# A change to a kernel

A Trainium2 kernel in Tile for eight cores. Each change is traced through the code before it is run; then its result is given, and at the end why.

## The inputs

From the reference program:

~~~python
kernel_name = 'mk_prb_d1_jaxref_r8_5d4ddb'
_drawn_inputs = setup_float32
def setup_float32(seed: int=0):
    np.random.seed(seed)
    _w = jnp.asarray
    def _L0_attn_setup():
        import jax, jax.numpy as jnp
        import numpy as np
        B, S, D = (2, 256, 128)
        H, DH = (16, 64)
        SCALE = DH ** (-0.5)
        key = jax.random.key(0)
        ks = jax.random.split(key, 5)
        def w(k, shape):
            return jax.random.normal(k, shape, dtype=jnp.float32) * 0.02
        return {'x': jax.random.normal(ks[0], (B, S, D), dtype=jnp.float32), 'Wq': w(ks[1], (D, H * DH)), 'Wk': w(ks[2], (D, H * DH)), 'Wv': w(ks[3], (D, H * DH)), 'Wo': w(ks[4], (H * DH, D)), 'bo': jnp.zeros((D,), dtype=jnp.float32)}
    _L0_attn_in = _L0_attn_setup()
    def _L0_ffn_setup():
        import jax, jax.numpy as jnp
        import numpy as np
        B, T, D, E = (4, 128, 128, 8)
        HD = 4 * D
        key = jax.random.key(0)
        k1, k2, k3, k4 = jax.random.split(key, 4)
        std = 0.5 * D ** (-0.5)
        bound = 3.0 ** 0.5 * std
        x = jax.random.normal(k1, (B, T, D), dtype=jnp.float32)
        router_w = jax.random.normal(k2, (E, D), dtype=jnp.float32) * 0.02
        expert_fc = jax.random.uniform(k3, (E, D, HD), dtype=jnp.float32, minval=-bound, maxval=bound)
        expert_proj = jax.random.normal(k4, (E, D, HD), dtype=jnp.float32) * 0.02
        return {'x': x, 'router_w': router_w, 'expert_fc': expert_fc, 'expert_proj': expert_proj}
    _L0_ffn_in = _L0_ffn_setup()
    _d = {'L0_attn_x': _L0_attn_in['x'], 'L0_attn_Wq': _L0_attn_in['Wq'], 'L0_attn_Wk': _L0_attn_in['Wk'], 'L0_attn_Wv': _L0_attn_in['Wv'], 'L0_attn_Wo': _L0_attn_in['Wo'], 'L0_attn_bo': _L0_attn_in['bo'], 'L0_ffn_router_w': _L0_ffn_in['router_w'], 'L0_ffn_expert_fc': _L0_ffn_in['expert_fc'], 'L0_ffn_expert_proj': _L0_ffn_in['expert_proj']}
    _x0 = _d['L0_attn_x']
    _d['L0_attn_x'] = jax.random.normal(jax.random.fold_in(jax.random.key(0), 1), (1, 2048, 128), dtype=_x0.dtype)
    del _x0
    return _d
def setup_float32(seed=0):
    import zlib
    import numpy as np
    out = dict(_drawn_inputs(seed))
    spreads = {'L0_attn_bo': (0.0, 0.316)}
    factors = {'L0_attn_Wq': 8.0, 'L0_attn_Wk': 8.0, 'L0_attn_Wv': 8.0, 'L0_attn_Wo': 8.0}
    for name, (base, spread) in spreads.items():
        noise = np.random.default_rng([zlib.crc32(name.encode()), seed]).standard_normal(out[name].shape)
        drawn = base * np.exp(spread * noise) if base else spread * noise
        out[name] = jnp.asarray(drawn.astype(out[name].dtype))
    for name, factor in factors.items():
        out[name] = (out[name] * factor).astype(out[name].dtype)
    return out
def setup_inputs():
    return {k: jnp.asarray(v).astype(jnp.bfloat16) for k, v in setup_float32(0).items()}
~~~

## The kernel

This version passes the check below.

~~~python
from contextlib import ExitStack
import concourse.bass as bass
from concourse import mybir
from concourse.masks import make_identity
BF = mybir.dt.bfloat16
F32 = mybir.dt.float32
ALU = mybir.AluOpType
ACTF = mybir.ActivationFunctionType
AX = mybir.AxisListType
ENG = mybir.EngineType
CORES = ("core_a", "core_b", "hbm")
GROUP = [list(range(8))]
LIMIT = 64.0
def input_shard_spec():
    return {
        "L0_attn_x": (None, CORES, None),
        "L0_attn_Wq": (None, CORES),
        "L0_attn_Wk": (None, CORES),
        "L0_attn_Wv": (None, CORES),
        "L0_ffn_expert_proj": (CORES, None, None),
    }
def sync_dep(tc, later, earlier, why):
    tc.add_manual_dep(later.ins, earlier.ins.name,
                      mybir.DependencyInfo(mybir.DependencyClass.Sync, mybir.DependencyReason.DATA), reason=why)
def kernel(tc, ins, outs):
    nc = tc.nc
    out = outs[0]
    x, wq, wk, wv = (ins["L0_attn_" + n] for n in ("x", "Wq", "Wk", "Wv"))
    wo, bo = ins["L0_attn_Wo"], ins["L0_attn_bo"]
    rw, fc, proj = (ins["L0_ffn_" + n] for n in ("router_w", "expert_fc", "expert_proj"))
    with tc.sbuf_pool(name="const", bufs=1) as cp, tc.sbuf_pool(name="work", bufs=2) as wp, \
            tc.sbuf_pool(name="pp", bufs=9) as pp, \
            tc.psum_pool(name="ps", bufs=2) as ps, tc.psum_pool(name="pb", bufs=2) as pb, tc.psum_pool(name="pa", bufs=1) as pa, \
            tc.manual_schedule(engines={ENG.PE, ENG.Activation, ENG.DVE, ENG.SP, ENG.Pool}), ExitStack() as stack:
        def C(shape, dt, name):
            return cp.tile(shape, dt, name=name)
        def S():
            return ps.tile([128, 2, 512], F32, name="S", tag="S")
        def B(dt=F32):
            return pb.tile([128, 512 if dt == F32 else 1024], dt, name="B", tag="B")
        exchange = []
        def post(key, last, dst, src, **pattern):
            cc, sems, shared = exchange[-1]
            if key not in shared:
                shared[key] = [next(sems), 0, []]
            entry = shared[key]
            entry[1] += cc.remote_dma_broadcast_einops(dst, src, remote_sem=entry[0], **pattern)
            entry[2].append(dst)
            if last:
                cc.wait_inc(entry[0], entry[1], acquire=entry[2])
        def gather(key, dst, src, last=True):
            post(key, last, dst, src, repeat="R p f -> S p R f")
        def alltoall(key, dst, src, last=True):
            post(key, last, dst, src, rearrange="R p S f -> S p R f")
        xt = [C([128, 128], BF, f"xt{t}") for t in range(2)]
        wk_s, wq_s, wv_s = C([128, 128], BF, "wk_s"), C([128, 128], BF, "wq_s"), C([128, 128], BF, "wv_s")
        nc.sync.dma_start(out=xt[0][:], in_=x[0, 0:128])
        nc.gpsimd.dma_start(out=wk_s[:], in_=wk[:, :])
        nc.sync.dma_start(out=xt[1][:], in_=x[0, 128:256])
        nc.sync.dma_start(out=wq_s[:], in_=wq[:, :])
        nc.sync.dma_start(out=wv_s[:], in_=wv[:, :])
        rw_s = C([8, 128], BF, "rw_s")
        nc.sync.dma_start(out=rw_s[:], in_=rw[:, :])
        pj_s = C([128, 512], BF, "pj_s")
        nc.sync.dma_start(out=pj_s[:], in_=proj[0])
        eps = C([128, 1], F32, "eps")
        nc.vector.memset(eps[:], 1e-5)
        warm = wp.tile([128, 1], F32, name="warm")
        nc.scalar.activation(warm[:], eps[:], ACTF.Sqrt)
        acc = [pa.tile([128, 512], F32, name=f"acc{i}") for i in range(2)]
        zero = C([128, 512], BF, "zero")
        nc.vector.memset(zero[:], 0.0)
        def spin(n, w=512):
            for _ in range(n):
                nc.tensor.matmul(acc[1][:, 0:w], lhsT=zero[:, 0:128], rhs=zero[:, 0:w], start=True, stop=True)
        spin(6)
        ident = C([128, 128], BF, "ident")
        make_identity(nc, ident[:])
        ones = C([128, 128], BF, "ones")
        nc.gpsimd.memset(ones[:], 1.0)
        iota8 = C([128, 8], F32, "iota8")
        nc.gpsimd.iota(iota8[:], pattern=[[1, 8]], base=0, channel_multiplier=0,
                       allow_small_or_imprecise_dtypes=True)
        v1 = C([128, 16, 2, 65], BF, "v1")
        nc.gpsimd.memset(v1[:, :, :, 64:65], 1.0)
        xall = [C([128, 8, 32 * nb], BF, f"xall{g}") for g, nb in enumerate((1, 3, 4))]
        pjt = C([128, 8, 512], BF, "pjt")
        kT = C([128, 2048], BF, "kT")
        qT = C([128, 8, 256], BF, "qT")
        otr = [C([128, 8, 128], BF, f"otr{t}") for t in range(2)]
        yall = [C([128, 8, 128], BF, f"yall{t}") for t in range(2)]
        accf = C([128, 2, 128], F32, "accf")
        og = [C([128, 8, 64 if u else 128], BF, f"og{u}") for u in range(3)]
        rest = C([128, 2, 8, 32], BF, "rest")
        ksq, qsq = C([128, 2048], BF, "ksq"), C([128, 2048], BF, "qsq")
        big = C([128, 4], BF, "big")
        y7 = [C([128, 128], BF, f"y7{u}") for u in range(3)]
        bigs = C([128, 8, 4], BF, "bigs")
        heads = C([128, 2], BF, "heads")
        unsafe = C([1, 1], mybir.dt.int32, "unsafe")
        mask = C([128, 2, 8], F32, "mask")
        xown = C([128, 2, 128], BF, "xown")
        shared = xall + [pjt, otr[0], otr[1], yall[0], yall[1], og[0], og[1], og[2], rest, bigs]
        cc = stack.enter_context(tc.collective(replica_groups=GROUP, shared_outs=[t[:] for t in shared], sems=7))
        exchange.append((cc, iter(cc.sems), {}))
        mvs, sds, xtp, evac = [], [], [], []
        raw = ps.tile([128, 2, 1024], BF, name="raw", tag="S")
        for t in range(2):
            nc.tensor.transpose(raw[:, 0, t * 128:(t + 1) * 128], xt[t][:], ident[:])
        for t in range(2):
            st = wp.tile([128, 6], F32, name="st")
            mv = C([128, 2], F32, f"mv{t}")
            nc.vector.bn_stats(out=st[:], in_=xt[t][:])
            nc.vector.bn_aggr(out=mv[:], in_=st[:])
            sd = wp.tile([128, 1], F32, name="sd")
            nc.scalar.activation(sd[:], mv[:, 1:2], ACTF.Sqrt, bias=eps[:])
            sds.append(sd)
            mvs.append(mv)
        xfirst = C([128, 32], BF, "xfirst")
        for t in range(2):
            xn = wp.tile([128, 128], BF, name="xn")
            rstd = wp.tile([128, 1], F32, name="rstd")
            nc.vector.reciprocal(rstd[:], sds[t][:])
            nc.vector.tensor_scalar(out=xn[:], in0=xt[t][:], scalar1=mvs[t][:, 0:1], scalar2=rstd[:],
                                    op0=ALU.subtract, op1=ALU.mult)
            xtp.append(B(BF))
            if t == 0:
                nc.tensor.transpose(xtp[0][:, 0:32], xn[0:32], ident[0:32, 0:32])
                nc.tensor.transpose(raw[:, 1, 0:128], xn[:], ident[:])
            else:
                nc.tensor.transpose(xtp[1][:, 0:128], xn[:], ident[:])
        nc.vector.tensor_copy(xfirst[:], xtp[0][:, 0:32])
        evac.append(nc.vector.tensor_copy(xown[:, 0], raw[:, 1, 0:128]))
        nc.tensor.transpose(raw[:, 0, 256:264], rw_s[:], ident[0:8, 0:8])
        evac.append(nc.vector.tensor_copy(xown[:, 1], xtp[1][:, 0:128]))
        nc.scalar.activation(warm[:], eps[:], ACTF.Exp)
        xraw = C([128, 264], BF, "xraw")
        nc.vector.tensor_copy(xraw[:], raw[:, 0, 0:264])
        bo_b = C([128, 128], BF, "bo_b")
        wo_s = C([128, 8, 128], BF, "wo_s")
        fc_s = [C([128, 2, 512], BF, f"fc_s{i}") for i in range(4)]
        for c in range(4):
            nc.tensor.matmul(acc[0][:, c * 128:(c + 1) * 128], lhsT=pj_s[:, c * 128:(c + 1) * 128], rhs=ident[:],
                             start=(c == 0), stop=True, skip_group_check=True)
        pjo = C([128, 512], BF, "pjo")
        gather("x0", xall[0][:], xfirst[:])
        gather("x1", xall[1][:], xown[:, 0, 32:128])
        gather("x2", xall[2][:], xown[:, 1])
        late = [nc.sync.dma_start(out=fc_s[i][:], in_=fc[2 * i:2 * i + 2].rearrange("e d h -> d e h")) for i in range(4)]
        late.append(nc.gpsimd.dma_start(out=bo_b[:], in_=bo[:].unsqueeze(0).broadcast_to([128, 128])))
        late.append(nc.sync.dma_start(out=wo_s[:], in_=wo.rearrange("(r p) d -> p r d", p=128)))
        for d in late:
            sync_dep(tc, d, evac[1], "the exchange of the tokens goes first on the DMA engines")
        nc.gpsimd.memset(heads[:], 0.0)
        nc.gpsimd.memset(heads[0:64, 0:1], 1.0)
        nc.gpsimd.memset(heads[64:128, 1:2], 1.0)
        lgs = C([128, 3, 8], F32, "lgs")
        def routing_mm():
            lg = B()
            for t in range(3):
                nc.tensor.matmul(lg[:, t * 8:t * 8 + 8], lhsT=xraw[:, t * 128:(t + 1) * 128] if t < 2 else ones[:],
                                 rhs=xraw[:, 256:264], start=(t == 0), stop=True, skip_group_check=True)
            nc.vector.tensor_copy(lgs[:].rearrange("p t e -> p (t e)"), lg[:, 0:24])
        mx8 = C([128, 2, 8], F32, "mx8")
        ix8 = C([128, 2, 8], mybir.dt.uint32, "ix8")
        ixf = C([128, 2], F32, "ixf")
        off = C([128, 2, 8], F32, "off")
        def routing_mean():
            for t in range(2):
                nc.gpsimd.tensor_scalar(out=off[:, t], in0=lgs[:, 2], scalar1=mvs[t][:, 0:1], scalar2=None, op0=ALU.mult)
            nc.gpsimd.tensor_tensor(lgs[:, 0:2], lgs[:, 0:2], off[:], op=ALU.subtract)
        def routing():
            for t in range(2):
                nc.vector.max(out=mx8[:, t], in_=lgs[:, t])
                nc.vector.max_index(out=ix8[:, t], in_max=mx8[:, t], in_values=lgs[:, t])
        def masks():
            nc.gpsimd.tensor_copy(ixf[:], ix8[:, :, 0])
            for t in range(2):
                nc.gpsimd.tensor_scalar(out=mask[:, t], in0=iota8[:], scalar1=ixf[:, t:t + 1], scalar2=None,
                                        op0=ALU.is_equal)
        def residual_start():
            for t in range(2):
                nc.gpsimd.tensor_tensor(accf[:, t], xt[t][:], bo_b[:], op=ALU.add)
        def square(dst, src):
            nc.gpsimd.tensor_tensor(dst, src, src, op=ALU.mult)
        def block(b):
            g, i = (0, 0) if b < 1 else (1, b - 1) if b < 4 else (2, b - 4)
            return xall[g][:, :, 32 * i:32 * i + 32]
        def keys(k, nk):
            g, i = (0, k) if k < 2 else (1, k - 2) if k < 8 else (2, k - 8)
            return xall[g][:].rearrange("p r f -> p (r f)")[:, i * 128:(i + nk) * 128]
        def q_mm(dst, j):
            nc.tensor.matmul(dst, lhsT=wq_s[:], rhs=block(j),
                             start=True, stop=True, skip_group_check=True)
        def q_one(j):
            s = B()
            q_mm(s[:, 0:256], j)
            nc.vector.tensor_copy(qT[:, j], s[:, 0:256])
        def q_two(j):
            s = B()
            q_mm(s[:, 0:256], j)
            q_mm(s[:, 256:512], j + 1)
            nc.vector.tensor_copy(qT[:, j:j + 2].rearrange("p j q -> p (j q)"), s[:])
        def k_mm(dst, k0, nk):
            nc.tensor.matmul(dst, lhsT=wk_s[:], rhs=keys(k0, nk), start=True, stop=True, skip_group_check=True)
        def k_copy(src, k0, nk):
            nc.vector.tensor_copy(kT[:, k0 * 128:(k0 + nk) * 128], src)
        def k_four(s, k0):
            k_mm(s[:], k0, 4)
            k_copy(s[:], k0, 4)
        def v_four(s, k0):
            for i in range(4):
                k = k0 + i
                nc.tensor.matmul(s[:, i * 128:(i + 1) * 128], lhsT=keys(k, 1), rhs=wv_s[:],
                                 start=(i == 0), stop=True, skip_group_check=True)
            nc.vector.tensor_copy(v1[:, k0:k0 + 4, :, 0:64], s[:].rearrange("p (k h d) -> p k h d", k=4, h=2))
        LAST = [(0, 128, 4 * i, 4) for i in range(4)] + [(q, 64, k, 8) for q in (128, 192) for k in (0, 8)]
        sS, pS = {}, {}
        def QK(n):
            j, kk = n // 8, n % 8
            s = sS[n] = S()
            q0, nq, k0, ni = (0, 256, 2 * kk, 2) if j < 7 else LAST[kk]
            for i in range(ni):
                k = k0 + i
                for h in range(2):
                    hs = slice(64 * h, 64 * h + 64)
                    nc.tensor.matmul(s[:, h, i * nq:(i + 1) * nq], lhsT=kT[hs, k * 128:(k + 1) * 128],
                                     rhs=qT[hs, j, q0:q0 + nq], start=(i == 0), stop=True, skip_group_check=True)
        def EXP(n):
            p = pS[n] = pp.tile([128, 2, 512], BF, name="p")
            nc.scalar.activation(p[:], sS.pop(n)[:], ACTF.Exp, scale=0.125)
        def PV(n):
            j, kk = n // 8, n % 8
            p = pS.pop(n)
            if j == 7:
                q0, nq, k0, ni = LAST[kk]
                for i in range(ni):
                    k = k0 + i
                    for h in range(2):
                        if nq == 128:
                            o, start = acc[0][:, h * 65:h * 65 + 65], k == 0 and h == 0
                        else:
                            o, start = acc[q0 == 128][64 * h:64 * h + 64, 0:65], k == 0
                        nc.tensor.matmul(o, lhsT=p[:, h, i * nq:(i + 1) * nq], rhs=v1[:, k, h, :], start=start, stop=(k == 15),
                                         skip_group_check=True)
                return
            for i in range(2):
                k = kk * 2 + i
                for h in range(2):
                    for u in range(2):
                        c = (h * 2 + u) * 65
                        for rb in range(2):
                            rs = slice(64 * rb, 64 * rb + 64)
                            nc.tensor.matmul(acc[rb][:, c:c + 65],
                                             lhsT=p[rs, h, i * 256 + u * 128:i * 256 + (u + 1) * 128],
                                             rhs=v1[rs, k, h, :],
                                             start=(k == 0 and h == 0 and u == 0), stop=(k == 15),
                                             skip_group_check=True)
        ons = {}
        def normalise(j):
            on = ons[j] = wp.tile([128, 2, 2, 64], BF, name="on")
            rl = wp.tile([128, 4, 1], F32, name="rl")
            half = wp.tile([128, 260], F32, name="half")
            nc.vector.tensor_copy(half[:], acc[0][:, 0:260])
            osum = wp.tile([128, 4, 65], F32, name="osum")
            nc.vector.tensor_tensor(osum[:].rearrange("p a b -> p (a b)"), acc[1][:, 0:260], half[:], op=ALU.add)
            nc.vector.reciprocal(rl[:], osum[:, :, 64:65])
            nc.vector.tensor_tensor(on[:].rearrange("p u h d -> p h u d"),
                                    osum[:, :, 0:64].rearrange("p (h u) d -> p h u d", h=2),
                                    rl[:].rearrange("p (h u) o -> p h u o", h=2).broadcast_to([128, 2, 2, 64]),
                                    op=ALU.mult)
        def normalise_last(u):
            if u == 0:
                on = wp.tile([128, 2, 64], BF, name="on7")
                rl = wp.tile([128, 2, 1], F32, name="rl7")
                src = acc[0][:, 0:130].rearrange("p (h d) -> p h d", d=65)
                nc.vector.reciprocal(rl[:], src[:, :, 64:65])
                nc.vector.tensor_tensor(on[:], src[:, :, 0:64], rl[:].broadcast_to([128, 2, 64]), op=ALU.mult)
            else:
                on = wp.tile([128, 64], BF, name="on8")
                rl = wp.tile([128, 1], F32, name="rl8")
                nc.vector.reciprocal(rl[:], acc[u == 1][:, 64:65])
                nc.vector.tensor_scalar(out=on[:], in0=acc[u == 1][:, 0:64], scalar1=rl[:], scalar2=None, op0=ALU.mult)
            ons[u] = on[:]
        def turn(on):
            s = B()
            nc.tensor.matmul(s[:, 0:128], lhsT=on.rearrange("p h d -> p (h d)"), rhs=ident[:], start=True, stop=True)
            ot = wp.tile([128, 128], BF, name="ot7")
            nc.vector.tensor_copy(ot[:], s[:, 0:128])
            return ot
        def send_last(u):
            on = ons.pop(u)
            if u == 0:
                gather("og0", og[0][:], turn(on)[:])
                return
            s = B()
            for h in range(2):
                hs = slice(64 * h, 64 * h + 64)
                nc.tensor.matmul(s[hs, 0:64], lhsT=on[hs], rhs=ident[hs, hs], start=True, stop=True, skip_group_check=True)
            ot = wp.tile([128, 64], BF, name="ot8")
            nc.vector.tensor_copy(ot[:], s[:, 0:64])
            gather(f"og{u}", og[u][:], ot[:])
        hl = C([128, 2, 128], BF, "hl")
        def split():
            nc.vector.tensor_copy(hl[:, 0], accf[:, 1])
            nc.vector.tensor_tensor(hl[:, 1], accf[:, 1], hl[:, 0], op=ALU.subtract)
        def residual():
            s = B()
            for i in range(2):
                nc.tensor.matmul(s[:, 32 * i:32 * i + 32], lhsT=hl[:, i], rhs=ident[:, 96:128], start=(i == 0), stop=True,
                                 skip_group_check=True)
            rt = wp.tile([128, 64], BF, name="rt")
            nc.vector.tensor_copy(rt[:], s[:, 0:64])
            for i in range(2):
                gather("rest", rest[:, i], rt[:, 32 * i:32 * i + 32], last=(i == 1))
        ys = {}
        PIECES = ((0, 4), (4, 6), (6, 8))
        def output_last(u, r0=0, r1=8):
            if r0 == 0:
                ys[u] = acc[1] if u == 0 else ps.tile([128, 1024 if u == 2 else 512], F32, name="So", tag="S")
            s = ys[u]
            lo, hi = PIECES[u]
            n = 32 * (hi - lo)
            parts = ((slice(0, n), 0, slice(0, 128)),) if u < 2 else \
                ((slice(0, 64), 0, slice(0, 64)), (slice(64, 128), 512, slice(64, 128)))
            for i in range(2 if r0 == 0 else 0):
                for rows, at0, cols in parts:
                    nc.tensor.matmul(s[rows, at0:at0 + cols.stop - cols.start], lhsT=rest[:, i, lo:hi].rearrange("p r f -> p (r f)"),
                                     rhs=ident[:, cols], start=(i == 0), stop=False, skip_group_check=True)
            for r in range(r0, r1):
                for rows, at0, cols in parts:
                    nc.tensor.matmul(s[rows, at0:at0 + cols.stop - cols.start], lhsT=og[u][:, r], rhs=wo_s[:, r, cols],
                                     start=False, stop=(r == 7), skip_group_check=True)
        def store_last(u):
            lo, hi = PIECES[u]
            s, y = ys.pop(u), y7[u]
            to = out[0].rearrange("(r t p) d -> r t p d", t=2, p=128)[lo:hi, 1, 96:128]
            if u < 2:
                n = 32 * (hi - lo)
                nc.vector.tensor_copy(y[0:n], s[0:n, 0:128])
                (nc.sync, nc.gpsimd)[u].dma_start(out=to, in_=y[0:n])
            else:
                left = nc.vector.tensor_copy(y[0:64, 0:64], s[0:64, 0:64])
                right = nc.scalar.copy(y[0:64, 64:128], s[64:128, 512:576])
                tc.declare_no_dep(right.ins, left.ins, reason="the two halves of the columns are apart")
                d = nc.sync.dma_start(out=to, in_=y[0:64])
                for half in (left, right):
                    sync_dep(tc, d, half, "the store takes both halves")
        def norms(src, c):
            s = B()
            for i in range(16):
                nc.tensor.matmul(s[:, 2 * i:2 * i + 2], lhsT=src[:, i * 128:(i + 1) * 128], rhs=heads[:],
                                 start=(i == 0), stop=True, skip_group_check=True)
            nc.vector.tensor_reduce(out=big[:, c:c + 2], in_=s[:, 0:32].rearrange("p (i h) -> p h i", h=2), axis=AX.X, op=ALU.max)
        top = C([32, 1], BF, "top")
        def norms_max():
            s = B()
            nc.tensor.matmul(s[0:32, 0:128], lhsT=bigs[:].rearrange("p r c -> p (r c)"), rhs=ident[:], start=True, stop=True)
            nc.vector.tensor_reduce(out=top[:], in_=s[0:32, 0:128], axis=AX.X, op=ALU.max)
        def norms_flag():
            s = B()
            nc.tensor.matmul(s[0:1, 0:32], lhsT=top[:], rhs=ident[0:32, 0:32], start=True, stop=True)
            tops = wp.tile([1, 8, 4], F32, name="tops")
            nc.vector.tensor_copy(tops[:].rearrange("p r c -> p (r c)"), s[0:1, 0:32])
            nc.vector.tensor_tensor(tops[:, :, 0:2], tops[:, :, 0:2], tops[:, :, 2:4], op=ALU.mult)
            most = wp.tile([1, 1], F32, name="most")
            nc.vector.tensor_reduce(out=most[:], in_=tops[:, :, 0:2], axis=AX.XY, op=ALU.max)
            nc.vector.tensor_scalar(out=unsafe[:], in0=most[:], scalar1=float((8 * LIMIT) ** 2), scalar2=None, op0=ALU.is_gt)
        onall = C([128, 32, 64], BF, "onall")
        headf = C([128, 2], F32, "headf")
        def guarded():
            nc.vector.tensor_copy(headf[:], heads[:])
            with tc.For_i(0, 2) as h:
                mine = wp.tile([128, 1], F32, name="mine")
                nc.vector.tensor_copy(mine[:], headf[:, bass.ds(h, 1)])
                vh = wp.tile([128, 16, 64], BF, name="vh")
                nc.vector.tensor_copy(vh[:].rearrange("p k d -> p k () d"), v1[:, :, bass.ds(h, 1), 0:64])
                with tc.For_i(0, 16) as i:
                    qc = wp.tile([128, 128], BF, name="qc")
                    nc.vector.tensor_scalar(out=qc[:], in0=qT[:].rearrange("p j q -> p (j q)")[:, bass.ds(i * 128, 128)],
                                            scalar1=mine[:], scalar2=None, op0=ALU.mult)
                    ss = [S(), S()]
                    for c in range(4):
                        nc.tensor.matmul(ss[c // 2][:, c % 2], lhsT=qc[:], rhs=kT[:, c * 512:(c + 1) * 512], start=True, stop=True)
                    mx = wp.tile([128, 2], F32, name="mx")
                    for c in range(2):
                        nc.vector.tensor_reduce(out=mx[:, c:c + 1], in_=ss[c][:].rearrange("p b f -> p (b f)"), axis=AX.X, op=ALU.max)
                    nm = wp.tile([128, 1], F32, name="nm")
                    nc.vector.tensor_tensor(nm[:], mx[:, 0:1], mx[:, 1:2], op=ALU.max)
                    nc.vector.tensor_scalar_mul(nm[:], nm[:], -0.125)
                    pg = wp.tile([128, 2, 1024], BF, name="pg")
                    ls = wp.tile([128, 2], F32, name="ls")
                    for c in range(2):
                        nc.scalar.activation(pg[:, c], ss[c][:].rearrange("p b f -> p (b f)"), ACTF.Exp, bias=nm[:],
                                             scale=0.125, accum_out=ls[:, c:c + 1])
                    rg = wp.tile([128, 1], F32, name="rg")
                    nc.vector.tensor_tensor(rg[:], ls[:, 0:1], ls[:, 1:2], op=ALU.add)
                    nc.vector.reciprocal(rg[:], rg[:])
                    pt = wp.tile([128, 16, 128], BF, name="pt")
                    for c in range(2):
                        tp = B(BF)
                        for k in range(8):
                            nc.tensor.transpose(tp[:, k * 128:(k + 1) * 128], pg[:, c, k * 128:(k + 1) * 128], ident[:])
                        nc.vector.tensor_copy(pt[:, 8 * c:8 * c + 8].rearrange("p c f -> p (c f)"), tp[:])
                    for k in range(16):
                        nc.tensor.matmul(acc[0][:, 0:64], lhsT=pt[:, k], rhs=vh[:, k], start=(k == 0), stop=(k == 15))
                    nc.vector.tensor_scalar(out=onall[:, bass.ds(i * 2 + h, 1)].rearrange("p o d -> p (o d)"), in0=acc[0][:, 0:64],
                                            scalar1=rg[:], scalar2=None, op0=ALU.mult)
        hqs, hrs = {}, {}
        def expert_h(e, b):
            s = B()
            for c in range(2):
                nc.tensor.matmul(s[:, c * 256:(c + 1) * 256],
                                 lhsT=fc_s[e // 2][:, e % 2, (2 * b + c) * 128:(2 * b + c + 1) * 128],
                                 rhs=xown[:].rearrange("p t f -> p (t f)"), start=(c == 0), stop=True, skip_group_check=True)
            hr = pp.tile([128, 512], BF, name="hr", bufs=4)
            nc.vector.tensor_scalar_max(hr[:], s[:], 0.0)
            if b == 0:
                hqs[e] = wp.tile([128, 4, 256], BF, name="hq")
            nc.gpsimd.tensor_tensor(hqs[e][:, 2 * b:2 * b + 2].rearrange("p c f -> p (c f)"), hr[:], hr[:], op=ALU.mult)
        def expert_o(e):
            s = B()
            hq = hqs.pop(e)
            for t in range(2):
                for c in range(4):
                    nc.tensor.matmul(s[:, t * 128:(t + 1) * 128], lhsT=hq[:, c, t * 128:(t + 1) * 128],
                                     rhs=pjt[:, e, c * 128:(c + 1) * 128], start=(t == 0 and c == 0), stop=(c == 3),
                                     skip_group_check=True)
            for t in range(2):
                nc.vector.scalar_tensor_tensor(out=accf[:, t], in0=s[:, t * 128:(t + 1) * 128],
                                               scalar=mask[:, t, e:e + 1], in1=accf[:, t], op0=ALU.mult, op1=ALU.add)
        def send(j):
            on = ons.pop(j)
            ot = wp.tile([128, 8, 32], BF, name="ot")
            s = B()
            for u in range(2):
                nc.tensor.matmul(s[:, u * 128:(u + 1) * 128], lhsT=on[:, u].rearrange("p h d -> p (h d)"),
                                 rhs=ident[:], start=(u == 0), stop=True, skip_group_check=True)
            nc.vector.tensor_copy(ot[:].rearrange("p r f -> p (r f)"), s[:, 0:256])
            alltoall("o" + "0000112"[j], otr[j // 4][:, :, 32 * (j % 4):32 * (j % 4) + 32], ot[:], last=j in (3, 5, 6))
        def output(t, lo, hi, key, last=True):
            output_add(output_mm(t, hi), t, lo, hi, key, last)
        def output_mm(t, hi, s=None, r0=0, r1=8):
            s = s or B()
            for r in range(r0, r1):
                nc.tensor.matmul(s[0:hi, 0:128], lhsT=otr[t][:, r, 0:hi], rhs=wo_s[:, r], start=(r == 0), stop=(r == 7))
            return s
        def output_add(s, t, lo, hi, key, last=True):
            y = wp.tile([128, 128], BF, name="y")
            nc.vector.tensor_tensor(y[lo:hi], s[lo:hi, 0:128], accf[lo:hi, t], op=ALU.add)
            gather(key, yall[t][lo:hi], y[lo:hi], last=last)
        def store(t, lo, hi, queue):
            queue.dma_start(out=out[0].rearrange("(r t p) d -> t p r d", t=2, p=128)[t, lo:hi], in_=yall[t][lo:hi])
        s = B()
        s1 = B()
        k_mm(s1[:, 0:256], 0, 2)
        q_mm(s[:, 0:256], 0)
        nc.scalar.copy(qT[:, 0], s[:, 0:256])
        nc.scalar.copy(pjo[:], acc[0][:])
        gather("pj", pjt[:], pjo[:])
        k_copy(s1[:, 0:256], 0, 2)
        k_mm(acc[1][:], 2, 4)
        QK(0)
        k_mm(acc[0][:, 0:256], 6, 2)
        k_copy(acc[1][:, 0:256], 2, 2)
        QK(1)
        k_copy(acc[1][:, 256:512], 4, 2)
        k_copy(acc[0][:, 0:256], 6, 2)
        events = {}
        def at(n, f, *a):
            events.setdefault(n, []).append(lambda: f(*a))
        at(0, lambda: k_four(B(), 8))
        at(1, lambda: k_four(B(), 12))
        at(2, lambda: v_four(acc[0], 0))
        at(2, lambda: v_four(acc[1], 4))
        at(3, lambda: v_four(B(), 8))
        at(3, lambda: v_four(B(), 12))
        at(5, q_one, 1)
        at(7, residual_start)
        at(7, routing_mm)
        at(7, routing_mean)
        at(12, routing)
        at(12, masks)
        for i, n in enumerate((16, 17, 18, 19)):
            at(n, lambda i=i: square(ksq[:, i * 512:(i + 1) * 512], kT[:, i * 512:(i + 1) * 512]))
        for i, n in enumerate((26, 27, 33, 49)):
            at(n, lambda i=i: square(qsq[:, i * 512:(i + 1) * 512], qT[:, 2 * i:2 * i + 2].rearrange("p j q -> p (j q)")))
        for j in range(7):
            at(8 * j + 8, normalise, j)
            at(8 * j + 11, send, j)
        at(7, q_one, 2)
        at(19, q_two, 3)
        for e, n in enumerate((9, 13, 21, 23, 29, 37, 39, 45)):
            at(n, expert_h, e, 0)
            at(n, expert_h, e, 1)
        for e, n in enumerate((15, 17, 25, 31, 33, 41, 47, 49)):
            at(n, expert_o, e)
        at(27, q_two, 5)
        at(43, q_one, 7)
        at(35, norms, ksq, 0)
        at(51, norms, qsq, 2)
        at(51, lambda: gather("big", bigs[:], big[:]))
        at(54, split)
        at(58, residual)
        at(53, output, 0, 0, 128, "y0", False)
        at(55, output, 1, 0, 64, "y0")
        at(55, store, 0, 0, 128, nc.sync)
        at(55, store, 1, 0, 64, nc.sync)
        at(57, norms_max)
        at(59, norms_flag)
        at(60, normalise_last, 0)
        at(61, send_last, 0)
        at(62, normalise_last, 1)
        late_y = []
        at(62, lambda: late_y.append(output_mm(1, 96, None, 0, 4)))
        at(63, send_last, 1)
        at(64, normalise_last, 2)
        at(64, lambda: output_mm(1, 96, late_y[0], 4, 8))
        at(64, lambda: output_add(late_y[0], 1, 64, 96, "y1"))
        at(64, output_last, 0, 0, 2)
        at(64, send_last, 2)
        at(64, store, 1, 64, 96, nc.scalar)
        at(64, output_last, 0, 2, 8)
        at(64, store_last, 0)
        at(64, output_last, 1)
        at(64, store_last, 1)
        at(64, output_last, 2)
        at(64, store_last, 2)
        pv_at = {0: 4, 1: 5, 2: 5, 3: 6, 4: 6, 5: 7, 6: 8, 7: 8}
        for n in range(9, 56, 2):
            pv_at[n - 1] = n + 1
        for j in range(1, 8):
            pv_at[8 * j] = 8 * j + 2
        for n in range(64 + 1):
            if 0 < n and n + 1 < 64:
                QK(n + 1)
            if n < 64:
                EXP(n)
            if n == 52:
                stack.close()
                cc = stack.enter_context(tc.collective(replica_groups=GROUP, shared_outs=[t[:] for t in [otr[1], rest] + yall + og], sems=7))
                exchange.append((cc, iter(cc.sems), {}))
            for i in range(64):
                if pv_at.get(i, i + 1) == n:
                    PV(i)
            for ev in events.get(n, ()):
                ev()
            if n == 62:
                flag = nc.values_load(unsafe[0:1, 0:1], min_val=0, max_val=1)
        stack.close()
        with tc.If(flag != 0):
            with tc.collective(replica_groups=GROUP, shared_outs=[t[:] for t in otr + yall + og], sems=7) as cc:
                exchange.append((cc, iter(cc.sems), {}))
                guarded()
                for j in range(7):
                    ons[j] = onall[:, 4 * j:4 * j + 4].rearrange("p (u h) d -> p u h d", u=2)
                    send(j)
                for u in range(2):
                    ot = turn(onall[:, 28 + 2 * u:30 + 2 * u])
                    if u == 0:
                        gather("og0", og[0][:], ot[:])
                    else:
                        for i in range(2):
                            gather(f"og{i + 1}", og[i + 1][:], ot[:, 64 * i:64 * i + 64])
                output(0, 0, 128, "y0", False)
                output(1, 0, 96, "y0")
                store(0, 0, 128, nc.sync)
                store(1, 0, 96, nc.sync)
                for u in range(3):
                    output_last(u)
                    store_last(u)
~~~

## The check

Each version is built for the chip and then run in the instruction-level simulator with its race detector on. The run must end, and the outputs must be finite and agree with the reference within bounds. A version can fail by a data race, a semaphore race, a deadlock, NaN or inf, wrong values, a read of memory that it has not written, or a refusal by the build. The simulator fills memory that was never written with NaN and refuses most reads of bytes that still belong to an earlier tile. Tile gives a tile its slot at its first write; tiles of one tag take their slots in the order in which the code first writes them, while other ready work may be reordered; a deadlock over slots is found when the kernel is built.

## Change 1, to the kernel above

~~~diff
--- before.py
+++ after.py
@@ -66,7 +66,7 @@
         eps = C([128, 1], F32, "eps")
         nc.vector.memset(eps[:], 1e-5)
         warm = wp.tile([128, 1], F32, name="warm")
-        nc.scalar.activation(warm[:], eps[:], ACTF.Sqrt)
+        nc.scalar.activation(warm[:], eps[:], ACTF.Exp)
         acc = [pa.tile([128, 512], F32, name=f"acc{i}") for i in range(2)]
         zero = C([128, 512], BF, "zero")
         nc.vector.memset(zero[:], 0.0)
@@ -78,6 +78,8 @@
         make_identity(nc, ident[:])
         ones = C([128, 128], BF, "ones")
         nc.gpsimd.memset(ones[:], 1.0)
+        mhalf = C([128, 1], F32, "mhalf")
+        nc.gpsimd.memset(mhalf[:], -0.5)
         iota8 = C([128, 8], F32, "iota8")
         nc.gpsimd.iota(iota8[:], pattern=[[1, 8]], base=0, channel_multiplier=0,
                        allow_small_or_imprecise_dtypes=True)
@@ -103,7 +105,7 @@
         shared = xall + [pjt, otr[0], otr[1], yall[0], yall[1], og[0], og[1], og[2], rest, bigs]
         cc = stack.enter_context(tc.collective(replica_groups=GROUP, shared_outs=[t[:] for t in shared], sems=7))
         exchange.append((cc, iter(cc.sems), {}))
-        mvs, sds, xtp, evac = [], [], [], []
+        mvs, rstds, xtp, evac = [], [], [], []
         raw = ps.tile([128, 2, 1024], BF, name="raw", tag="S")
         for t in range(2):
             nc.tensor.transpose(raw[:, 0, t * 128:(t + 1) * 128], xt[t][:], ident[:])
@@ -112,16 +114,15 @@
             mv = C([128, 2], F32, f"mv{t}")
             nc.vector.bn_stats(out=st[:], in_=xt[t][:])
             nc.vector.bn_aggr(out=mv[:], in_=st[:])
-            sd = wp.tile([128, 1], F32, name="sd")
-            nc.scalar.activation(sd[:], mv[:, 1:2], ACTF.Sqrt, bias=eps[:])
-            sds.append(sd)
+            rstd = wp.tile([128, 1], F32, name="rstd")
+            nc.gpsimd.tensor_scalar(out=rstd[:], in0=mv[:, 1:2], scalar1=1e-5, scalar2=None, op0=ALU.add)
+            nc.gpsimd.tensor_tensor(rstd[:], rstd[:], mhalf[:], op=ALU.pow)
+            rstds.append(rstd)
             mvs.append(mv)
         xfirst = C([128, 32], BF, "xfirst")
         for t in range(2):
             xn = wp.tile([128, 128], BF, name="xn")
-            rstd = wp.tile([128, 1], F32, name="rstd")
-            nc.vector.reciprocal(rstd[:], sds[t][:])
-            nc.vector.tensor_scalar(out=xn[:], in0=xt[t][:], scalar1=mvs[t][:, 0:1], scalar2=rstd[:],
+            nc.vector.tensor_scalar(out=xn[:], in0=xt[t][:], scalar1=mvs[t][:, 0:1], scalar2=rstds[t][:],
                                     op0=ALU.subtract, op1=ALU.mult)
             xtp.append(B(BF))
             if t == 0:
@@ -133,7 +134,6 @@
         evac.append(nc.vector.tensor_copy(xown[:, 0], raw[:, 1, 0:128]))
         nc.tensor.transpose(raw[:, 0, 256:264], rw_s[:], ident[0:8, 0:8])
         evac.append(nc.vector.tensor_copy(xown[:, 1], xtp[1][:, 0:128]))
-        nc.scalar.activation(warm[:], eps[:], ACTF.Exp)
         xraw = C([128, 264], BF, "xraw")
         nc.vector.tensor_copy(xraw[:], raw[:, 0, 0:264])
         bo_b = C([128, 128], BF, "bo_b")
~~~

### Trace

1. The diff, hunk by hunk.
   - Hunk 1: the first `nc.scalar.activation(warm[:], eps[:], …)` takes `ACTF.Exp` in place of `ACTF.Sqrt`. It touches `warm` (pool `work`, tag `warm`) and `eps`.
   - Hunk 2: new constant `mhalf`, [128, 1] fp32 in `const`, memset to -0.5 on Pool, between the `ones` memset and `iota8`.
   - Hunk 3: the Python list `sds` becomes `rstds`.
   - Hunk 4: the ScalarE `Sqrt` into `sd` goes. `rstd` (tag `rstd`, `work`, bufs=2) is now made in the statistics loop and written by two Pool instructions: add 1e-5, then `pow` with `mhalf`, in place.
   - Hunk 5: the VectorE `reciprocal` goes, and `tensor_scalar` takes `scalar2=rstds[t][:]`.
   - Hunk 6: the later `Exp` into `warm` goes.
   No PSUM bank, explicit semaphore or collective buffer is altered.

2. Hunk 1 and hunk 6, `warm`. The writer is now a single `nc.scalar.activation(warm[:], eps[:], ACTF.Exp)`. It reads `eps`, written just above by `nc.vector.memset(eps[:], 1e-5)`. Does anything read `warm`? No printed line does, in either version; it serves only to bring the table in. Does removing the second write remove a wait that another instruction used? The second write came after the evacuation copies in program order, but it read only `eps`, and nothing depended on `warm`. The remaining ScalarE work in the main path is `EXP`, `nc.scalar.copy` and a `nc.scalar` DMA. The Trainium skill, in "ScalarE: Activation LUTs", says copy is a filler function in every table set, and that the compiler places a load before each activation that needs one. A missing set is therefore not a danger here. `eps` now has one reader, which comes after its memset.

3. Hunk 2, `mhalf`. Who writes its bytes before the first read? `nc.gpsimd.memset(mhalf[:], -0.5)` covers all 128 partitions and the one column. The readers are the two `pow` instructions, later on the same Pool queue. Each Q7 core serves partitions 16k to 16k+15 of both instructions, and operands start at partition 0 in both, so no core reads another core's partitions. Tile also tracks this dependency. The space is one small constant, and the tag `sd` disappears; the change is too small to sum.

4. Hunk 4, slots of `rstd`. The pool `work` has bufs=2. t=0: `rstd` is first written by the Pool add and takes slot 0. t=1: the second `rstd` takes slot 1. Both are alive until the second loop reads them: `rstds[0]` at t=0 and `rstds[1]` at t=1. Is a third tile of that tag made? Every other tile has another tag: `rl`, `rl7`, `rl8`, `rg`, `rt`. Two tiles in two slots need no release, so no wait for a slot can arise. Before, the tag `sd` carried two live tiles in the same manner. The name is given explicitly, and the allocation line is now in the first loop only, so there is no duplicate.

5. The values of `rstd`, by hand. `bn_aggr` writes `mv[:, 0:1]` as the mean and `mv[:, 1:2]` as the variance, as the old `Sqrt` line and the unchanged `scalar1=mvs[t][:, 0:1]` use them. Pool add: variance + 1e-5. Pool pow: (variance + 1e-5)^(-0.5). Old: 1 / sqrt(variance + 1e-5). They are the same quantity. For a token of 128 normal values the variance is near 1, so `rstd` is near 1. Could the base be zero or negative, giving NaN? A variance is non-negative and 1e-5 is added before the power, so the base is positive. Operand order: `in0` is `rstd`, `in1` is `mhalf`; is it base first? `ALU.subtract` through the same call, `tensor_tensor(lgs, lgs, off, op=subtract)`, gives in0 op in1, so base to exponent follows. A reversed order would raise -0.5 to about 1.00001 and give NaN; the subtract convention speaks against it.

6. Legality of the new Pool instructions. `tensor_scalar` with a scalar immediate on Pool: the passing code has `nc.gpsimd.tensor_scalar(out=off[:, t], …)` with `scalar1` a pointer, and an immediate is the simpler form. All operands are in SBUF: `mv` and `mhalf` come from `const`, `rstd` from `work`. The rule that GpSimd cannot touch PSUM is kept. Is `ALU.pow` allowed in `tensor_tensor` on Pool? The Trainium skill does not say which ALU operations GpSimd's elementwise path takes. All three operands are fp32 [128, 1] of equal shape. The skill describes that path as software on the Q7 cores computing in fp32, which makes a power plausible, but no line settles it. This stays the open risk, for a build refusal.

7. The in-place `pow`: `rstd` is both output and in0, at the same element of the same partition, so no element is read after another's write. The add before it wrote the same partitions from the same cores, and Tile tracks the read-after-write between the two instructions. A fully covered tile is written before it is read, so there is no NaN from unwritten bytes.

8. Hunk 5, cross-engine waits. VectorE order: `bn_stats` 0, `bn_aggr` 0, `bn_stats` 1, `bn_aggr` 1, then `tensor_scalar` 0 waiting for Pool's `pow` 0, then `tensor_scalar` 1 waiting for `pow` 1. Pool order: add 0 waiting for `bn_aggr` 0, pow 0, add 1 waiting for `bn_aggr` 1, pow 1. Does a cycle exist? Both `bn_aggr` instructions precede every VectorE wait on Pool, and Pool's earlier work (among it `make_identity`, memsets, `iota`, the DMA of `wk_s`) waits on nothing in these loops. The order has no cycle. PE transposes `xn` after `tensor_scalar`, as before.

9. Operands of that `tensor_scalar`: in0 `xt[t]` is bf16, and scalar1 and scalar2 are both fp32 pointers, so the skill's rule that two [P, 1] scalars share a dtype ("VectorE: DVE Perf Modes") holds. All start at partition 0, so no quadrant differs.

10. Removed waits. The old chain was VectorE to ScalarE to VectorE; the new one is VectorE to Pool to VectorE. Did the ScalarE `Sqrt` order anything else? It wrote only `sd`, read only by the removed `reciprocal`. The tail's `sync_dep(tc, d, evac[1], …)` still names the VectorE copy. No name `sds` or `sd` remains in use. The guarded branch touches none of these tiles.

11. Precision. `xn` is rounded to bf16 at once, so a small error of the Pool power is hidden. The routing logits use `xraw` and the mean, not `rstd`, so the chosen expert cannot flip through this change. The row norms of keys see only the same rounding.

12. Weighing. Races, slots, deadlock and unwritten reads close at steps 2, 3, 4, 7 and 8. Values close at steps 5 and 11. The riskiest new access is the in-place `pow` on Pool: its data are covered by the add above it and `nc.gpsimd.memset(mhalf[:], -0.5)`, and its order by the tracked dependency. Whether the build takes `ALU.pow` there is the one residue, with a refusal as the next most likely result. The forecast is a pass.

Verdict before the run: it passes the check (chance of passing: 85 in 100).

### Result

The version passed the check.

## Why change 1 passed

A near version was refused by the build:

~~~text
AssertionError: tensor_scalar on nc.gpsimd: op0=add and op1=pow must each be one of bypass, add, subtract, mult, max, min, is_equal, is_gt, is_ge, is_le, is_lt, the Pool engine's TENSOR_SCALAR op set (neuron-cc: NCC_IXCG966 "Instruction engine check failed (Pool)"; a bit-vector op pair is a Vector-engine-only form there, NCC_IBIR766). not_equal and the bit-vector ops run on nc.vector.tensor_scalar; divide, pow, mod and abs_max on neither engine's tensor_scalar
~~~

From that version to this one:

~~~diff
--- before.py
+++ after.py
@@ -79,4 +79,6 @@
         ones = C([128, 128], BF, "ones")
         nc.gpsimd.memset(ones[:], 1.0)
+        mhalf = C([128, 1], F32, "mhalf")
+        nc.gpsimd.memset(mhalf[:], -0.5)
         iota8 = C([128, 8], F32, "iota8")
         nc.gpsimd.iota(iota8[:], pattern=[[1, 8]], base=0, channel_multiplier=0,
@@ -114,5 +116,6 @@
             nc.vector.bn_aggr(out=mv[:], in_=st[:])
             rstd = wp.tile([128, 1], F32, name="rstd")
-            nc.gpsimd.tensor_scalar(out=rstd[:], in0=mv[:, 1:2], scalar1=1e-5, scalar2=-0.5, op0=ALU.add, op1=ALU.pow)
+            nc.gpsimd.tensor_scalar(out=rstd[:], in0=mv[:, 1:2], scalar1=1e-5, scalar2=None, op0=ALU.add)
+            nc.gpsimd.tensor_tensor(rstd[:], rstd[:], mhalf[:], op=ALU.pow)
             rstds.append(rstd)
             mvs.append(mv)
~~~

The easiest place to break was raising the variance to the power -0.5 on Pool. The near version fused both steps: `nc.gpsimd.tensor_scalar(… scalar1=1e-5, scalar2=-0.5, op0=ALU.add, op1=ALU.pow)`. The message refuses it: Pool's `tensor_scalar` op set holds `add` but not `pow`, and `pow` is legal on neither engine's `tensor_scalar`. That rule comes from the message.

This version keeps only `op0=ALU.add` in `tensor_scalar` and moves the power to `nc.gpsimd.tensor_tensor(rstd[:], rstd[:], mhalf[:], op=ALU.pow)`. The run shows that the build accepts this form. It needs a tensor of exponents, which `nc.gpsimd.memset(mhalf[:], -0.5)` writes on all 128 partitions beforehand.

The rest follows from the code. The base is a variance plus 1e-5, so it stays positive. The power equals the old square root followed by the reciprocal. The tag `rstd` has two tiles for two slots. Tile orders `bn_aggr`, the add, the power and the VectorE `tensor_scalar` that reads `rstds[t][:]`. `mhalf` and `rstd` both start at partition 0, so of these two tiles each Q7 core reads only partitions it wrote. The `Sqrt` removed wrote only `sd`, which nothing reads now. The chip itself is not run.

The trace in hindsight. The deciding step is 6, which rightly left one doubt open: whether `ALU.pow` is taken by Pool's `tensor_tensor`. It rested on a guess ("makes a power plausible"); the pass settles that the build accepts it. The pass also settles step 5's operand order, base first: a base of -0.5 under a fractional exponent would not give a finite result. Step 6 called the immediate form of `tensor_scalar` the simpler one; the accepted add shows that the build takes that form for `add`, while the near version shows that the op, not the immediate, was refused. The closures in steps 3, 4, 7 and 8 stand on printed lines.

To carry over. When arithmetic moves to Pool, check each ALU op against the op set of that very instruction form: here `pow` is refused in `tensor_scalar` and accepted in `tensor_tensor` with a written exponent tile.
